# A change to a kernel

A Trainium2 kernel in raw Bass. Each change is traced through the code before it is run; then its result is given, and at the end why.

## The inputs

From the reference program:

~~~python
kernel_name = 'mk_flamingo_gated_d2_seqx_r4_a4b20e'
~~~

The reference program's inputs, by name, type and shape:

~~~text
x: float32 [16, 256, 256]
ctx_1024: float32 [16, 256, 256]
itok_BxSx2_0_63: int32 [16, 256, 2]
mask_Bx1xSxS2_ik1: int32 [16, 1, 256, 256]
g_xattn: float32 [2]
g_ffn: float32 [2]
L0_xattn_Wq: float32 [256, 256]
L0_xattn_bq: float32 [256]
L0_xattn_Wk: float32 [256, 256]
L0_xattn_bk: float32 [256]
L0_xattn_Wv: float32 [256, 256]
L0_xattn_bv: float32 [256]
L0_xattn_Wp: float32 [256, 256]
L0_xattn_bp: float32 [256]
L0_ffn_gate_w: float32 [8, 256]
L0_ffn_gate_bias: float32 [8]
L0_ffn_w1: float32 [8, 512, 256]
L0_ffn_w2: float32 [8, 256, 512]
L0_ffn_w3: float32 [8, 512, 256]
L0_ffn_sw1: float32 [512, 256]
L0_ffn_sw2: float32 [256, 512]
L0_ffn_sw3: float32 [512, 256]
L1_xattn_W_q: float32 [256, 1024]
L1_xattn_b_q: float32 [1024]
L1_xattn_W_k: float32 [256, 1024]
L1_xattn_b_k: float32 [1024]
L1_xattn_W_v: float32 [256, 1024]
L1_xattn_b_v: float32 [1024]
L1_xattn_W_o: float32 [1024, 256]
L1_xattn_b_o: float32 [256]
L1_ffn_clip_x: float32 [1]
L1_ffn_clip_down: float32 [1]
L1_ffn_w_gate: float32 [704, 256]
L1_ffn_w_up: float32 [704, 256]
L1_ffn_w_down: float32 [256, 704]
~~~

## The kernel

This version passes the check below. Parts that the changes do not touch are left out, as marked.

~~~python
import concourse.bass as bass
from concourse import mybir
from contextlib import ExitStack
import math
import numpy as np
F32 = mybir.dt.float32
F16 = mybir.dt.float16
BF16 = mybir.dt.bfloat16
I32 = mybir.dt.int32
U32 = mybir.dt.uint32
ACT = mybir.ActivationFunctionType
ALU = mybir.AluOpType
AX = mybir.AxisListType
B, S, D = 16, 256, 256
P = 128
TILES = B * S // P
KD = D // P
# ... lines 18 to 21 left out
    def __init__(self, sem, per, start=1):
        self.sem, self.per, self.start = sem, per, start
    def wait(self, eng, b, k):
        eng.wait_ge(self.sem, b * self.per + k + self.start)
class Chain:
    def __init__(self, sem, per):
        self.sem, self.per = sem, per
    def begin(self, b):
        self.b, self.k = b, 0
    def link(self, eng, ins):
        self.k += 1
        ins.then_inc(self.sem, 1)
        eng.wait_ge(self.sem, self.b * self.per + self.k)
    def end(self):
        assert self.k == self.per, (self.k, self.per)
class Scope:
    taken = []
    def __init__(self, nc, ctx, tag):
        self.nc, self.ctx, self.tag = nc, ctx, tag
    def sb(self, name, shape, dt=F32):
        return self.ctx.enter_context(self.nc.sbuf_tensor(f"{self.tag}_{name}", shape, dt))
    def ps(self, name, shape, dt=F32):
        return self.ctx.enter_context(self.nc.psum_tensor(f"{self.tag}_{name}", shape, dt))
    def sem(self, name):
        sem = self.nc.alloc_semaphore(f"{self.tag}_{name}")
        Scope.taken.append(sem)
        return sem
    def counter(self, name, per, start=1):
        sig = Counter(self.sem(name), per, start)
        if start:
            self.nc.sync.sem_inc(sig.sem, start)
        return sig
# ... lines 54 to 59 left out
def three_products(nc, out, a_hi, a_lo, b_hi, b_lo, chunks):
    n = 0
    last = None
    for kt in range(chunks):
        for a, b in ((a_hi, b_hi), (a_hi, b_lo), (a_lo, b_hi)):
            last = nc.tensor.matmul(out, a(kt), b(kt), start=(n == 0), stop=(n == 3 * chunks - 1))
            n += 1
    return last
# ... lines 68 to 116 left out
            def link(ins):
                ch.link(dve, ins)
# ... lines 119 to 153 left out
def layernorm_stats(nc, ctx, tag, X, st, mean, rstd, whole=False):
# ... lines 155 to 171 left out
            def link(ins):
                ch.link(dve, ins)
# ... lines 174 to 191 left out
def load_split(nc, ctx, tag, jobs, width, beside=None):
    s = Scope(nc, ctx, tag)
    NS = min(len(jobs), 4)
    stage = [s.sb(f"stage{i}", [P, width]) for i in range(NS)]
    loaded = [s.sem(f"loaded{i}") for i in range(NS)]
    hi_ready, lo_ready = s.sem("hi_ready"), s.sem("lo_ready")
# ... lines 198 to 243 left out
def attention0(nc, ctx, X, st, mean, rstd, ctxT_d, w_d, bias_d, consts):
# ... lines 245 to 251 left out
    W = {n: (s.sb(f"w{n}h", [P, KD * D], F16), s.sb(f"w{n}l", [P, KD * D], F16)) for n in "qkvp"}
# ... lines 253 to 335 left out
    with nc.Block() as block:
        @block.sync
        def _(sp):
            for i, n in enumerate("qkvp"):
                sp.dma_start(bias[:, i, :], bias_d[n].partition_broadcast(2)).then_inc(consts_in, 16)
            src = ctxT_d.rearrange("(k p) t -> p k t", p=P)
# ... lines 342 to 360 left out
        def _(pool):
# ... lines 362 to 375 left out
            def work(b, par):
# ... lines 377 to 379 left out
                def link(ins):
                    rope_steps.link(pool, ins)
                def rope(raw, stack, high, low, full, done):
# ... lines 383 to 396 left out
                    rows = stack[:].rearrange("p t h r -> p (t h) r")
# ... lines 398 to 411 left out
                def dots(which, stack, row, dot, done):
                    def go():
# ... lines 414 to 417 left out
                        rows, d = stack[:].rearrange("p t h r -> p (t h) r"), cr[:, which, :, :].rearrange("p t h -> p (t h)")
# ... lines 419 to 427 left out
        def _(pe):
            pe.wait_ge(cleared, CLEARED)
            pe.wait_ge(bias_steps, 4)
            def with_bias(out, which, a_hi, a_lo, j):
                n = "qkvp"[which]
                ts = slice(j * P, (j + 1) * P)
# ... lines 434 to 629 left out
        def _(dve):
# ... lines 631 to 641 left out
            def work(b, par):
# ... lines 643 to 690 left out
                def low():
                    o_hi.wait(dve, b, 1)
                    nc.vector.tensor_tensor(ol[:].rearrange("p k t -> p (k t)"), pG[:], oh[:].rearrange("p k t -> p (k t)"),
                                            ALU.subtract).then_inc(o_lo.sem, 1)
# ... lines 695 to 710 left out
def attention1(nc, ctx, X, XW, st, ctxT_d, mask_d, bias_d, consts, POS, GW, y_d):
# ... lines 712 to 747 left out
    rstd = [s.sb(f"rstd{i}", [P, 2]) for i in range(2)]
# ... lines 749 to 808 left out
    with nc.Block() as block:
        @block.sync
        def _(sp):
# ... lines 812 to 815 left out
            src = ctxT_d.rearrange("(k p) t -> p k t", p=P)
# ... lines 817 to 841 left out
        def _(pool):
# ... lines 843 to 863 left out
            def front(b, par):
# ... lines 865 to 867 left out
                def split(q):
# ... lines 869 to 874 left out
                    nc.gpsimd.tensor_tensor(KN[1][:, pr, :], k32[q % 2][:], KN[0][:, pr, :], ALU.subtract).then_inc(k_split.sem, 1)
# ... lines 876 to 892 left out
        def _(pe):
# ... lines 894 to 902 left out
            def front(b, par):
# ... lines 904 to 935 left out
                def values(n, kt):
# ... lines 937 to 942 left out
                    ts, cs = slice(j * P, (j + 1) * P), slice(half * 512, half * 512 + 512)
# ... lines 944 to 951 left out
            def back(b, par):
# ... lines 953 to 988 left out
                def project(p2):
# ... lines 990 to 992 left out
                    for j in range(2):
                        ts = slice(j * P, (j + 1) * P)
# ... lines 995 to 1005 left out
        def _(act):
            act.wait_ge(consts_in, 64)
            nc.scalar.activation(bvh[:], bvt[:], ACT.Copy).then_inc(folds, 1)
            nc.scalar.activation(bqk[:, 0, :], bqk[:, 0, :], ACT.Copy, scale=float(dh) ** -0.5).then_inc(folds, 1)
            act.wait_ge(folds, 2)
            def front(b, par):
                def context_high():
# ... lines 1013 to 1015 left out
                    nc.scalar.activation(ch[par][:], ctxin[:], ACT.Copy).then_inc(ctx_hi.sem, 1)
                def inputs():
                    f_full.wait(act, b, 1)
                    nc.scalar.activation(xh[:].rearrange("p k t -> p (k t)"), pF[par][:], ACT.Copy).then_inc(x_hi.sem, 1)
# ... lines 1020 to 1026 left out
                def values(n):
# ... lines 1028 to 1031 left out
                    nc.scalar.activation(VH[par][:, j, half * 512:half * 512 + 512], pF[(9 + n + par) % 2][:], ACT.Copy).then_inc(v_hi.sem, 1)
                return plan((0, context_high), (START, inputs), *[(QUERIES[2 * q + 1], lambda q=q: queries(q)) for q in range(4)],
                            *[(VALUES[2 * q + 1], lambda q=q: values(q)) for q in range(4)])
            def back(b, par):
# ... lines 1036 to 1042 left out
                def high(u):
# ... lines 1044 to 1047 left out
                    nc.scalar.activation(PH[p2 % 2][:, :, :, j * P:(j + 1) * P].rearrange("p a k q -> p (a k) q"),
                                         pT[u % 2][:].rearrange("p a k q -> p (a k) q"), ACT.Copy).then_inc(p_hi.sem, 1)
                def out_high(p2):
                    pv_full.wait(act, b, p2 + 1)
                    nc.scalar.activation(oh[p2 % 2][:], pO[:], ACT.Copy, scale=1.0 / LIFT).then_inc(o_hi.sem, 1)
# ... lines 1053 to 1057 left out
        def _(dve):
            dve.wait_ge(consts_in, 64)
            dve.wait_ge(folds, 2)
            nc.vector.tensor_tensor(bvl[:], bvt[:], bvh[:], ALU.subtract).then_inc(folded, 1)
# ... lines 1062 to 1064 left out
            def comb(b, par, turn):
                def link(ins):
                    comb_steps.link(dve, ins)
                def add(q):
# ... lines 1069 to 1075 left out
                    nc.vector.scalar_tensor_tensor(x, routed[par][q][:], GW[:, k, bass.ds(2 * b + j, 1)], x, ALU.mult, ALU.add).then_inc(combined.sem, 1)
# ... lines 1077 to 1096 left out
            def front(b, par):
# ... lines 1098 to 1105 left out
                def inputs():
                    x_hi.wait(dve, b, 1)
                    nc.vector.tensor_tensor(xl[:].rearrange("p k t -> p (k t)"), pF[par][:], xh[:].rearrange("p k t -> p (k t)"),
                                            ALU.subtract).then_inc(x_lo.sem, 1)
# ... lines 1110 to 1116 left out
                def queries(q):
                    q_hi.wait(dve, b, q + 1)
                    for a in range(2):
                        p2 = 2 * q + a
                        last = nc.vector.scalar_tensor_tensor(QN[1][:, p2, :], pF[(5 + q + par) % 2][:, a * S:(a + 1) * S], bqk[:, 0, p2:p2 + 1],
                                                              QN[0][:, p2, :], ALU.add, ALU.subtract)
                    last.then_inc(q_lo.sem, 1)
                def values(n):
                    j, half = n // 2, n % 2
                    cs = slice(half * 512, half * 512 + 512)
                    v_hi.wait(dve, b, n + 1)
                    nc.vector.tensor_tensor(VL[par][:, j, cs], pF[(9 + n + par) % 2][:], VH[par][:, j, cs], ALU.subtract).then_inc(v_lo.sem, 1)
# ... lines 1129 to 1131 left out
            def back(b, par):
# ... lines 1133 to 1138 left out
                def low(u):
                    p2, j = u // 2, u % 2
                    p_hi.wait(dve, b, u + 1)
                    f = "p a k q -> p (a k) q"
                    nc.vector.tensor_tensor(PL[p2 % 2][:, :, :, j * P:(j + 1) * P].rearrange(f), pT[u % 2][:].rearrange(f),
                                            PH[p2 % 2][:, :, :, j * P:(j + 1) * P].rearrange(f), ALU.subtract).then_inc(p_lo.sem, 1)
                def out_low(p2):
                    o_hi.wait(dve, b, p2 + 1)
                    nc.vector.scalar_tensor_tensor(ol[p2 % 2][:], pO[:], 1.0 / LIFT, oh[p2 % 2][:], ALU.mult, ALU.subtract).then_inc(o_lo.sem, 1)
# ... lines 1148 to 1158 left out
                    for j in range(2):
                        last = tile_stats(nc, X, st, 2 * b + j)
                    last.then_inc(measured.sem, 1)
                return {}, plan(*[(u, lambda u=u: maxima(u)) for u in range(UNITS)], *[(u + LAG_R, lambda u=u: inverse(u)) for u in range(UNITS)],
                            *[(u + LAG_T, lambda u=u: low(u)) for u in range(UNITS)],
                            *[(2 * p2 + LAG_PV, lambda p2=p2: out_low(p2)) for p2 in range(PAIRS)], (END, finish), (END + 1, statistics))
            batches(dve, comb, front, back)
            measured.wait(dve, B, 0)
# ... lines 1167 to 1175 stand in the diff
    stage = [s.sb(f"stage{i}", [P, KD * F0]) for i in range(NS)]
# ... lines 1177 to 1204 stand in the diff
            dve.wait_ge(gate_hi, 1)
            nc.vector.tensor_tensor(gwl[:], gin[:], gwh[:], ALU.subtract).then_inc(gate_lo, 1)
            def low(t):
                hi_ready.wait(dve, t, 1)
                nc.vector.tensor_tensor(row[t % NR][:, 1, :], xn[t % 2][:], row[t % NR][:, 0, :], ALU.subtract).then_inc(lo_ready.sem, 1)
            def keep(t):
                xt_full.wait(dve, t, 1)
                nc.vector.tensor_copy(XT[:, :, :, t * P:(t + 1) * P], pX[t % 2][:]).then_inc(xt_ready.sem, 1)
            low(0)
            for t in range(1, TILES):
                low(t)
# ... lines 1216 to 1218 left out
        def _(act):
            act.wait_ge(gate_in, 16)
            nc.scalar.activation(gwh[:], gin[:], ACT.Copy).then_inc(gate_hi, 1)
            def normalise(t):
                if t > 1:
                    lo_ready.wait(act, t, -1)
                nc.scalar.activation(xn[t % 2][:], X[:, t, :], ACT.Identity, bias=nb[:, t:t + 1], scale=rstd[:, t:t + 1]).then_inc(xn_ready.sem, 1)
            def high(t):
                xn_ready.wait(act, t, 1)
                if t >= NR:
# ... lines 1229 to 1259 stand in the diff
            def transposes(t):
                lo_ready.wait(pe, t, 1)
                if t > 1:
                    xt_ready.wait(pe, t, -1)
                for part in range(2):
                    for kt in range(KD):
                        last = nc.tensor.transpose(pX[t % 2][:, part, kt, :], row[t % NR][:, part, kt * P:(kt + 1) * P], consts[1][:])
# ... lines 1267 to 1283 stand in the diff
    BLOCKS, BT = TILES // 4, 4 * P
# ... lines 1285 to 1291 stand in the diff
    oh = [s.sb(f"oh{k}", TE) for k in range(TOPK)]
    w = s.sb("w", [P, TOPK, TILES])
    picked = s.sb("picked", TE, BF16)
    eidx = s.sb("eidx", TE)
    earlier, ones = s.sb("earlier", [P, P], BF16), s.sb("ones", [P, P], BF16)
    excl, tot = s.sb("excl", TE), s.sb("tot", TE)
    scan = (bi, cand)
    steps, more = s.sb("steps", [P, NE, TILES]), s.sb("more", [P, NE, TILES])
    tiles = s.sb("tiles", [P, NE])
    ends = [s.sb(f"ends{i}", [P, NE]) for i in range(2)]
    first = s.sb("first", [P, NE])
    posf = s.sb("posf", [P, TOPK, TILES])
    sid, tok, lane = s.sb("sid", [P, SLOT_TILES]), s.sb("tok", [P, TILES]), s.sb("lane", [P, P])
    ecmp, ef = pair[:].rearrange("p (s e) -> p s e", e=NE), s.sb("ef", [P, SLOT_TILES])
    stage = [s.sb(f"stage{q}", [P, KD * F0 // 2]) for q in range(2)]
# ... lines 1307 to 1309 left out
    eidx_i, steps_i = row_of(excl).bitcast(I32).rearrange("p (t e) -> p t e", e=NE), row_of(tot).bitcast(I32).rearrange("p (e t) -> p e t", e=NE)
    lane_i, sid_i, tok_i = whole_i[:, 0:P], whole_i[:, P:P + SLOT_TILES], whole_i[:, P + SLOT_TILES:P + SLOT_TILES + TILES]
    GROUP, MIDDLE = 4, 2048.0
    GROUPS = TOPK * TILES // GROUP
    inner, outer, rest = more[:, 0:2, :], more[:, 2:4, :], more[:, 4:6, :]
    where = [row_of(t).bitcast(F16).rearrange("p (g n) -> p g n", g=GROUP) for t in (excl, tot)]
    which = [row_of(t).bitcast(F16)[:, 0:GROUP * SLOT_TILES].rearrange("p (g n) -> p g n", g=GROUP) for t in (tmp, sc)]
    equal = row_of(steps).bitcast(F16)[:, 0:GROUP * SLOT_TILES].rearrange("p (g n) -> p g n", g=GROUP)
    pG, pU = [s.ps(f"pG{i}", [P, BT]) for i in range(2)], [s.ps(f"pU{i}", [P, BT]) for i in range(2)]
# ... lines 1319 to 1325 stand in the diff
    halves = [(src[:, q * src.shape[1] // 2:(q + 1) * src.shape[1] // 2, :], hi[:, q * F0:(q + 1) * F0], lo[:, q * F0:(q + 1) * F0])
# ... lines 1327 to 1340 stand in the diff
            nc.gpsimd.iota(eidx_i, pattern=[[0, TILES], [1, NE]], base=0, channel_multiplier=0).then_inc(iotas, 1)
            nc.gpsimd.iota(tok_i, pattern=[[P, TILES]], base=0, channel_multiplier=1).then_inc(iotas, 1)
            nc.gpsimd.iota(steps_i, pattern=[[0, NE], [P, TILES]], base=0, channel_multiplier=0).then_inc(iotas, 1)
            nc.gpsimd.iota(sid_i, pattern=[[1, SLOT_TILES]], base=0, channel_multiplier=0).then_inc(iotas, 1)
            nc.gpsimd.iota(lane_i, pattern=[[1, P]], base=0, channel_multiplier=0).then_inc(iotas, 1)
            nc.gpsimd.memset(earlier[:], 0.0).then_inc(iotas, 1)
            nc.gpsimd.memset(ones[:], 1.0).then_inc(iotas, 1)
            pool.wait_ge(iotas, 7)
            nc.gpsimd.affine_select(out=earlier[:], in_=earlier[:], compare_op=ALU.is_ge, fill=1.0, base=0,
# ... lines 1350 to 1356 stand in the diff
                n, m = g // FK, g % FK
                ts, fs = slice(n * BT, (n + 1) * BT), slice(m * P, (m + 1) * P)
                for bank, W, full, free in ((pG, W1, gate_full, silu_ready), (pU, W3, up_full, h_ready)):
                    if g > 1:
                        free.wait(pe, g, -1)
                    three_products(nc, bank[g % 2][:], lambda kt: W[0][:, NE, kt, fs], lambda kt: W[1][:, NE, kt, fs],
                                   lambda kt: XT[:, 0, kt, ts], lambda kt: XT[:, 1, kt, ts], KD).then_inc(full.sem, 1)
            def down(t):
                j = t % 4
                hl_ready.wait(pe, (t // 4 + 1) * FK, 0)
                if t > 1:
                    y_out.wait(pe, t, -1)
                js = slice(j * P, (j + 1) * P)
                three_products(nc, pY[t % 2][:], lambda k: hh[:, k, js], lambda k: hl[:, k, js],
                               lambda k: W2[0][:, NE, k, :], lambda k: W2[1][:, NE, k, :], FK).then_inc(y_full.sem, 1)
# ... lines 1372 to 1377 left out
            for g in range(STEPS):
                up(g)
                if 0 < g - IDS_AT <= GROUPS:
                    identities(g - IDS_AT - 1)
                if g == COUNT_AT:
# ... lines 1383 to 1392 left out
        def _(act):
            act.wait_ge(exp_in, 1)
            nc.scalar.activation(sc[:], tmp[:], ACT.Exp).then_inc(exp_out, 1)
            def silu(g):
                gate_full.wait(act, g, 1)
                if g:
                    h_ready.wait(act, g, 0)
                nc.scalar.activation(SG[:], pG[g % 2][:], ACT.Silu).then_inc(silu_ready.sem, 1)
            def high(g):
                n, m = g // FK, g % FK
                h_ready.wait(act, g, 1)
                if n:
                    y_full.wait(act, 4 * n, 0)
                nc.scalar.activation(hh[:, m, :], h[:], ACT.Copy).then_inc(hh_ready.sem, 1)
            def weight_high(n):
                src, hi, lo = halves[n]
                act.wait_ge(staged[n % 2], 16 * (n // 2 + 1))
# ... lines 1410 to 1418 stand in the diff
            ch = Chain(route_steps, 0)
            ch.begin(0)
            def link(ins):
                ch.link(dve, ins)
            def over_e(ap):
                return ap.unsqueeze(2).broadcast_to(TE)
            def flat(t):
# ... lines 1426 to 1429 left out
            def patterns(n):
                if n > 1:
                    dve.wait_ge(hot_used, n - 1)
                link(V.tensor_tensor(equal, sid[:].unsqueeze(1).broadcast_to([P, GROUP, SLOT_TILES]),
                                     pairs(outer, n).unsqueeze(2).broadcast_to([P, GROUP, SLOT_TILES]), ALU.is_equal))
                V.tensor_tensor(where[n % 2], lane[:].unsqueeze(1).broadcast_to([P, GROUP, P]),
                                pairs(inner, n).unsqueeze(2).broadcast_to([P, GROUP, P]), ALU.is_equal)
                link(V.tensor_tensor(which[n % 2], equal, pairs(tok, n).unsqueeze(2).broadcast_to([P, GROUP, SLOT_TILES]), ALU.mult))
# ... lines 1438 to 1450 stand in the diff
                link(V.reduce_sum(sm[:], sc[:], AX.X))
                link(V.reciprocal(sm[:], sm[:]))
                link(V.tensor_tensor(sc[:], sc[:], over_e(sm[:]), ALU.mult))
                link(V.tensor_tensor(bi, sc[:], gb[:].unsqueeze(1).broadcast_to(TE), ALU.add))
            def choose(k):
                link(V.reduce_max(mx[:], bi, AX.X))
                link(V.tensor_tensor(tmp[:], bi, over_e(mx[:]), ALU.is_equal))
                link(V.scalar_tensor_tensor(flat(cand), flat(eidx), -float(NE), flat(tmp), ALU.add, ALU.mult))
                link(V.tensor_reduce(mx[:], cand, AX.X, ALU.min))
                link(V.tensor_scalar(mx[:], mx[:], float(NE), None, ALU.add))
# ... lines 1461 to 1471 left out
            def running(pair):
                src, n = (tot, 0) if pair == 0 else (scan[1], 2)
                for sh in ((1, 2), (4, 8, 16))[pair]:
                    dst = scan[n % 2]
                    V.tensor_copy(dst[:, 0:sh, :], src[:, 0:sh, :])
                    link(V.tensor_tensor(dst[:, sh:, :], src[:, sh:, :], src[:, :TILES - sh, :], ALU.add))
                    src, n = dst, n + 1
            def expert_starts():
                incl = scan[0]
                link(V.tensor_tensor(more[:], incl[:, TILES - 1, :].unsqueeze(2).broadcast_to([P, NE, TILES]), steps[:], ALU.is_gt))
                link(V.reduce_sum(tiles[:], more[:], AX.X))
                src, n = tiles, 0
                for sh in (1, 2, 4):
                    dst = ends[n % 2]
                    V.tensor_copy(dst[:, 0:sh], src[:, 0:sh])
                    link(V.tensor_tensor(dst[:, sh:], src[:, sh:], src[:, :NE - sh], ALU.add))
                    src, n = dst, n + 1
                link(V.tensor_tensor(first[:], ends[0][:], tiles[:], ALU.subtract))
                link(V.tensor_scalar(first[:], first[:], float(P), None, ALU.mult))
            def positions():
                link(V.tensor_tensor(excl[:], excl[:], scan[0][:], ALU.add))
                link(V.tensor_tensor(excl[:], excl[:], tot[:], ALU.subtract))
                link(V.tensor_tensor(excl[:], excl[:], first[:].unsqueeze(1).broadcast_to(TE), ALU.add))
# ... lines 1495 to 1501 stand in the diff
                V.scalar_tensor_tensor(inner.rearrange("p k t -> p (k t)"), outer.rearrange("p k t -> p (k t)"), -float(P),
                                       posf[:].rearrange("p k t -> p (k t)"), ALU.mult, ALU.add).then_inc(placed, 1)
                dve.wait_ge(placed, 1)
            def expert_table():
                link(V.tensor_scalar(GW[:], w[:], gates[:, 2:3], None, ALU.mult))
                link(V.tensor_tensor(ecmp, sid[:].unsqueeze(2).broadcast_to([P, SLOT_TILES, NE]),
                                     ends[0][:].unsqueeze(1).broadcast_to([P, SLOT_TILES, NE]), ALU.is_ge))
                link(V.reduce_sum(ef[:], ecmp, AX.X))
                link(V.tensor_scalar(ef[:], ef[:], float(NE - 1), None, ALU.min))
                link(V.tensor_copy(ETAB[:], ef[0:1, :]))
# ... lines 1512 to 1520 stand in the diff
                    running(0)
                elif g == COUNT_AT + 2:
# ... lines 1523 to 1531 stand in the diff
            def hidden(g):
                up_full.wait(dve, g, 1)
                silu_ready.wait(dve, g, 1)
                if g:
                    hh_ready.wait(dve, g, 0)
                    hl_ready.wait(dve, g, 0)
                V.tensor_tensor(h[:], SG[:], pU[g % 2][:], ALU.mult).then_inc(h_ready.sem, 1)
            def low(g):
                n, m = g // FK, g % FK
                hh_ready.wait(dve, g, 1)
                if n:
                    y_full.wait(dve, 4 * n, 0)
                V.tensor_tensor(hl[:, m, :], h[:], hh[:, m, :], ALU.subtract).then_inc(hl_ready.sem, 1)
            def result(t):
                y_full.wait(dve, t, 1)
                V.scalar_tensor_tensor(X[:, t, :], pY[t % 2][:], gates[:, 2:3], X[:, t, :], ALU.mult, ALU.add).then_inc(y_out.sem, 1)
# ... lines 1548 to 1558 stand in the diff
            dve.wait_ge(hot_used, GROUPS)
            V.tensor_scalar(IDS[:], pI[:], MIDDLE, None, ALU.add)
def steps_of(eng, n, step):
    step(0, 0, lambda d: d // 4, True, False)
    with eng.Fori(0, n // 4 - 1) as i:
        for u in range(1, 5):
            step(i * 4 + u, u % 4, lambda d: i + (u + d) // 4, False, False)
    for st in range(n - 3, n):
        step(st, st % 4, lambda d: (st + d) // 4, False, st == n - 1)
def mlp_phase(nc, ctx, tag, n, W1, W3, W2, consts, routed, ahead):
    ident, ident16, gates = consts[0], consts[1], consts[7]
    s = Scope(nc, ctx, tag)
    SG, h = s.sb("SG", [P, F0]), s.sb("h", [P, F0])
    hh, hl = s.sb("hh", [P, FK, P], F16), s.sb("hl", [P, FK, P], F16)
    pG, pU, pH = s.ps("pG", [P, F0]), s.ps("pU", [P, F0]), s.ps("pH", [P, FK * P])
    pY = s.ps("pY", [P, D])
    gate_full, up_full = s.counter("gate_full", 1), s.counter("up_full", 1)
    silu_ready, h_ready = s.counter("silu_ready", 1), s.counter("h_ready", 1)
    ht_full, hh_ready, hl_ready = s.counter("ht_full", 1), s.counter("hh_ready", 1), s.counter("hl_ready", 1)
    y_full, y_out = s.counter("y_full", 1), s.counter("y_out", 1)
    if routed:
        IDS, ETAB, rows_d, y_d = routed
# ... lines 1581 to 1584 left out
        pX = s.ps("pX", [P, 2, KD, P], F16)
        idx_ready = s.counter("idx_ready", 1)
        gathered = [s.counter(f"gathered{i}", 16, start=0) for i in range(4)]
        stored = [s.counter(f"stored{i}", 16) for i in range(4)]
        xt_full, xt_ready = s.counter("xt_full", 1), s.counter("xt_ready", 1)
    if ahead:
        XW, next_w_d = ahead
        stage = [s.sb(f"stage{i}", [P, KD * F0]) for i in range(2)]
        staged = [s.sem(f"staged{i}") for i in range(2)]
# ... lines 1594 to 1596 left out
        def columns(j, part):
            return XW[:, 2 * (j // 2) + part, (j % 2) * KD * F0:(j % 2 + 1) * KD * F0]
        def next_load(eng, j):
            src = next_w_d["qkvo"[j // 2]].rearrange("(k p) n -> p k n", p=P)
            k = src.shape[1] // 2
            eng.dma_start(stage[j % 2][:].rearrange("p (k n) -> p k n", k=k), src[:, (j % 2) * k:(j % 2 + 1) * k, :]).then_inc(staged[j % 2], 16)
    with nc.Block() as block:
        if routed:
            @block.gpsimd
            def _(pool):
                def next_low(j):
                    pool.wait_ge(next_hi, j + 1)
                    nc.gpsimd.tensor_tensor(columns(j, 1), stage[j % 2][:], columns(j, 0), ALU.subtract).then_inc(next_lo, 1)
                def gather(st, q):
                    nc.gpsimd.tensor_copy(idx[q][:], IDS[:, bass.ds(st, 1)]).then_inc(idx_ready.sem, 1)
                    idx_ready.wait(pool, st, 1)
                    nc.gpsimd.nop(nofuse=True)
                    nc.gpsimd.indirect_dma_start(out=xg[q][:].rearrange("p a d -> p (a d)"), out_offset=None, in_=rows_d,
# ... lines 1615 to 1626 left out
            def _(sp):
                yv = y_d.rearrange("(s p) d -> s p d", p=P)
                with sp.Fori(0, n // 4) as i:
                    for q in range(4):
                        st = i * 4 + q
                        y_out.wait(sp, st, 1)
                        sp.dma_start(yv[bass.ds(st, 1), :, :].rearrange("a p d -> (a p) d"), yb[q][:]).then_inc(stored[q].sem, 16)
                for q in range(4):
                    stored[q].wait(sp, n // 4, 0)
        @block.tensor
        def _(pe):
# ... lines 1638 to 1648 left out
            def down(st):
                e = expert(st)
                hl_ready.wait(pe, st, 1)
                y_out.wait(pe, st, 0)
                three_products(nc, pY[:], lambda k: hh[:, k, :], lambda k: hl[:, k, :],
                               lambda k: W2[0][:, e, k, :].rearrange("p a n -> p (a n)"),
                               lambda k: W2[1][:, e, k, :].rearrange("p a n -> p (a n)"), FK).then_inc(y_full.sem, 1)
            def step(st, q, turn, first, last_one):
                if routed:
# ... lines 1658 to 1662 left out
                    src = xt[q % 2]
# ... lines 1664 to 1667 left out
                for out, W, full, free in ((pG, W1, gate_full, silu_ready), (pU, W3, up_full, h_ready)):
                    free.wait(pe, st, 0)
                    three_products(nc, out[:], ah, al, lambda kt: W[0][:, e, kt, :].rearrange("p a n -> p (a n)"),
                                   lambda kt: W[1][:, e, kt, :].rearrange("p a n -> p (a n)"), KD).then_inc(full.sem, 1)
                if not first:
                    down(st - 1)
                h_ready.wait(pe, st, 1)
                hl_ready.wait(pe, st, 0)
# ... lines 1676 to 1682 left out
        def _(act):
            def step(st, q, turn, first, last_one):
                gate_full.wait(act, st, 1)
                h_ready.wait(act, st, 0)
                nc.scalar.activation(SG[:], pG[:], ACT.Silu).then_inc(silu_ready.sem, 1)
                ht_full.wait(act, st, 1)
                nc.scalar.activation(hh[:].rearrange("p k t -> p (k t)"), pH[:], ACT.Copy).then_inc(hh_ready.sem, 1)
            def next_high(j):
# ... lines 1691 to 1693 left out
                act.wait_ge(staged[j % 2], 16 * (j // 2 + 1))
                nc.scalar.activation(columns(j, 0), stage[j % 2][:], ACT.Copy).then_inc(next_hi, 1)
            if ahead:
# ... lines 1697 to 1699 left out
                for j, (i0, i1) in enumerate(SPANS):
# ... lines 1701 to 1710 left out
        def _(dve):
# ... lines 1712 to 1714 left out
            def result(st, q, it):
                y_full.wait(dve, st, 1)
                stored[q].wait(dve, it, 0)
                nc.vector.tensor_copy(yb[q][:], pY[:]).then_inc(y_out.sem, 1)
            def step(st, q, turn, first, last_one):
                if routed:
                    if first:
                        xt_copy(0, 0)
                    if not last_one:
                        up_full.wait(dve, st, 0)
                        xt_copy(st + 1, q + 1)
                up_full.wait(dve, st, 1)
                silu_ready.wait(dve, st, 1)
                ht_full.wait(dve, st, 0)
                nc.vector.tensor_tensor(h[:], SG[:], pU[:], ALU.mult).then_inc(h_ready.sem, 1)
                if not first:
                    result(st - 1, (q - 1) % 4, turn(-1))
                hh_ready.wait(dve, st, 1)
                nc.vector.tensor_tensor(hl[:].rearrange("p k t -> p (k t)"), pH[:], hh[:].rearrange("p k t -> p (k t)"),
                                        ALU.subtract).then_inc(hl_ready.sem, 1)
                if last_one:
                    result(st, q, turn(0))
            steps_of(dve, n, step)
            y_out.wait(dve, n, 0)
def moe(nc, ctx, X, XW, mean, rstd, w_d, gw_d, gb_d, next_w_d, consts, scratch, POS, GW):
    rows_d, y_d = scratch
    s = Scope(nc, ctx, "mo")
    W = {n: tuple(s.sb(f"{n}{part}", [P, NE + 1, FK if n == "w2" else KD, D if n == "w2" else F0], F16) for part in "hl")
         for n in ("w1", "w3", "w2")}
    XT = XW[:].rearrange("p (s k h) n -> p s k (h n)", s=2, k=KD)
# ... lines 1745 to 1758 stand in the diff
IT = -(-I1 // P)
LASTROWS = I1 - (IT - 1) * P
BLK = 512
QMAX = 127.0
def quant_weights(nc, ctx, wg_d, wu_d, wd_d, WG, WU, WD, sg, su, WDS, consts):
    ident, identb = consts[0], consts[2]
    s = Scope(nc, ctx, "qw")
    nat = [s.sb(f"nat{i}", [P, IT, D]) for i in range(2)]
# ... lines 1767 to 1774 left out
    pW = [s.ps(f"pW{i}", [P, KD, 4 * P], BF16) for i in range(2)]
    pD = s.ps("pD", [P, KD * P])
    loaded, padded, steps, ready, full, out = (s.sem(x) for x in ("loaded", "padded", "steps", "ready", "full", "out"))
    with nc.Block() as block:
        @block.sync
        def _(sp):
            for n, src in ((0, wg_d), (1, wu_d)):
                sp.dma_start(nat[n][:, 0:IT - 1, :], src[0:(IT - 1) * P, :].rearrange("(m p) d -> p m d", p=P)).then_inc(loaded, 16)
                sp.wait_ge(padded, n + 1)
                sp.dma_start(nat[n][0:LASTROWS, IT - 1, :], src[(IT - 1) * P:I1, :]).then_inc(loaded, 16)
# ... lines 1785 to 1791 left out
        def _(dve):
# ... lines 1793 to 1796 left out
            for src, m, r, sc, dst, cols in ((nat[0], mx[0], rv[0], sg, q[0], IT), (nat[1], mx[1], rv[1], su, q[1], IT),
                                             (natd, mxd, rvd, mxd, qd, KD)):
                ch.link(dve, V.tensor_reduce(m[:], src[:], AX.X, ALU.max, apply_absolute_value=True))
                ch.link(dve, V.tensor_scalar(sc[:], m[:], 1.0 / QMAX, None, ALU.mult))
                ch.link(dve, V.reciprocal(r[:], sc[:]))
                for i in range(cols):
                    ch.link(dve, V.tensor_scalar(src[:, i, :], src[:, i, :], r[:, i:i + 1], QMAX, ALU.mult, ALU.min))
                ch.link(dve, V.tensor_scalar(src[:], src[:], -QMAX - 1.0, ROUND, ALU.max, ALU.add))
                V.tensor_scalar(dst[:], src[:], ROUND, None, ALU.subtract).then_inc(ready, 1)
# ... lines 1806 to 1810 left out
        def _(pe):
# ... lines 1812 to 1822 left out
            for m0 in (0, 3):
                pe.wait_ge(out, n - 1)
                for m in range(m0, m0 + 3):
                    rows = min(P, I1 - m * P)
# ... lines 1827 to 1833 left out
        def _(act):
            n = 0
            for W in (WG, WU):
                for m0 in (0, 4):
                    w = min(4, IT - m0)
                    act.wait_ge(full, n + 1)
                    nc.scalar.activation(W[:, :, m0 * P:(m0 + w) * P], pW[n % 2][:, :, 0:w * P], ACT.Copy).then_inc(out, 1)
                    n += 1
            for m0 in (0, 3):
                act.wait_ge(full, n + 1)
                for m in range(m0, m0 + 3):
                    rows = min(P, I1 - m * P)
# ... lines 1846 to 1851 left out
def ffn1(nc, ctx, X, mean, rstd, w_d, clip_d, out_d, consts):
# ... lines 1853 to 1868 left out
    def scale_steps(name, which, col):
        row, top = s.sb(f"{name}row", [1, P]), s.sb(f"{name}top", [1, 1])
# ... lines 1871 to 1887 left out
    with ExitStack() as c2:
# ... lines 1889 to 1897 left out
        s.ctx = c2
        col_ready, scale_pe, scale_dve = scale_steps("a", 0, mcol[:])
        s.ctx = keep
        nc.all_engine_barrier()
        with nc.Block() as block:
            @block.sync
            def _(sp):
                sp.dma_start(clip[:, 0:1], clip_d[0].partition_broadcast(P)).then_inc(clip_in, 16)
                sp.dma_start(clip[:, 1:2], clip_d[1].partition_broadcast(P)).then_inc(clip_in, 16)
# ... lines 1907 to 1911 left out
            def _(act):
# ... lines 1913 to 1919 left out
                def keep(n, q):
                    xt_full.wait(act, n, 1)
                    nc.scalar.activation(XQT[:, :, bass.ts(n, BLK)], pX[q][:], ACT.Copy).then_inc(xt_out.sem, 1)
# ... lines 1923 to 1973 left out
    with ExitStack() as c2:
# ... lines 1975 to 1981 left out
        silu, h_ready, maxed = s2.counter("silu", IT), s2.counter("h_ready", IT), s2.counter("maxed", IT)
        with nc.Block() as block:
# ... lines 1984 to 1997 left out
            def _(act):
                act.wait_ge(scales, 2)
                with act.Fori(0, NBLK) as n:
                    for m in range(IT):
                        rows = min(P, I1 - m * P)
                        g_full.wait(act, n, m + 1)
                        h_ready.wait(act, n, max(m - 1, 0))
                        nc.scalar.activation(SG[m % 2][0:rows, :], pG[m % 2][0:rows, :], ACT.Silu, scale=sgx[0:rows, m:m + 1]).then_inc(silu.sem, 1)
            @block.vector
            def _(dve):
# ... lines 2008 to 2012 left out
                def largest(n, m):
                    h_ready.wait(dve, n, m + 1)
                    V.tensor_reduce(hmx[:, bass.ds(n, 1), m], HT[:, bass.ds(n, 1), m, :].rearrange("p a t -> p (a t)"), AX.X, ALU.max,
                                    apply_absolute_value=True).then_inc(maxed.sem, 1)
                with dve.Fori(0, NBLK) as n:
                    for m in range(IT):
                        rows = min(P, I1 - m * P)
                        u_full.wait(dve, n, m + 1)
                        silu.wait(dve, n, m + 1)
                        V.scalar_tensor_tensor(HT[0:rows, bass.ds(n, 1), m, :].rearrange("p a t -> p (a t)"), pU[m % 2][0:rows, :],
                                               sux[0:rows, m:m + 1], SG[m % 2][0:rows, :], ALU.mult, ALU.mult).then_inc(h_ready.sem, 1)
# ... lines 2024 to 2028 left out
    with ExitStack() as c2:
# ... lines 2030 to 2035 left out
        hq_ready, y_full, scaled, added = s2.counter("hq_ready", 1), s2.counter("y_full", 2), s2.counter("scaled", 2), s2.counter("added", 2)
        stored = s2.sem("stored")
        keep = s.ctx
        s.ctx = c2
        col_ready, scale_pe, scale_dve = scale_steps("b", 1, hcol[:])
        s.ctx = keep
        nc.all_engine_barrier()
        with nc.Block() as block:
            @block.vector
            def _(dve):
# ... lines 2046 to 2051 left out
                def round_block(n, q):
                    hq = HQ[q][:].rearrange("p m t -> p (m t)")
                    rounded.wait(dve, n, 1)
                    if not isinstance(n, int):
                        y_full.wait(dve, n, -2)
# ... lines 2057 to 2089 left out
            def _(pe):
                scale_pe(pe)
                with pe.Fori(0, NBLK // 2) as i:
                    for q in range(2):
                        n = i * 2 + q
                        hq_ready.wait(pe, n, 1)
                        for half in range(2):
                            scaled.wait(pe, n, 0)
                            for j in range(2):
                                t = 2 * half + j
                                for m in range(IT):
                                    rows = min(P, I1 - m * P)
# ... lines 2102 to 2111 left out
def network(nc, out_d, scratch, x_d, ctxT_d, itok_d, mask_d, g_x_d, g_f_d, w0, b0, wm, gate_w_d, gate_b_d, w1, b1, wf, clip_d):
    with ExitStack() as ctx:
        s = Scope(nc, ctx, "g")
        X = s.sb("X", [P, TILES, D])
        consts = (s.sb("ident", [P, P]), s.sb("ident16", [P, P], F16), s.sb("identb", [P, P], BF16), s.sb("is0", [P, 1]),
                  s.sb("not0", [P, 1]), None, None, s.sb("gates", [P, 4]))
        POS, GW = s.sb("POS", [P, TOPK, TILES], U32), s.sb("GW", [P, TOPK, TILES])
        st, mean, rstd = s.sb("st", [P, TILES, 6]), s.sb("mean", [P, TILES]), s.sb("rstd", [P, TILES])
# ... lines 2120 to 2131 left out
        with ExitStack() as c2:
            XW = Scope(nc, c2, "xw").sb("XW", [P, 8, TILES * P // 2], F16)
# ... lines 2134 to 2143 left out
def kernel(**inputs):
# ... lines 2145 to 2166 left out
    w1 = {n: given(f"w1{n}", v[f"L1_xattn_W_{n}"]) for n in "qkvo"}
# ... lines 2168 to 2170 left out
    scratch = (nc.dram_tensor("rows", [B * S, 2 * D], F16, kind="Internal").ap(),
# ... lines 2172 to 2176 left out
~~~

## The check

Each version is built for the chip and then run in the instruction-level simulator with its race detector on. The run must end, and the outputs must be finite and agree with the reference within bounds. A version can fail by a data race, a semaphore race, a deadlock, NaN or inf, wrong values, a read of memory that it has not written, or a refusal by the build. The simulator fills memory that was never written with NaN and refuses most reads of bytes that still belong to an earlier tile.

## Change 1, to the kernel above

~~~diff
--- before.py
+++ after.py
@@ -1167,9 +1167,9 @@
 NE, TOPK, F0 = 8, 2, 512
 FK = F0 // P
 SLOT_TILES = TOPK * TILES + NE
-def moe_router(nc, ctx, X, mean, rstd, XT, gw_d, rows_d, L, consts, jobs):
+def moe_router(nc, ctx, X, mean, rstd, XT, gw_d, gb_d, gb, rows_d, L, consts, jobs):
     s = Scope(nc, ctx, "mr")
-    NS, NR = 4, 4
+    NS, NR, NL, PIECE = 4, 4, 3, F0 // 2
     xn = [s.sb(f"xn{i}", [P, D]) for i in range(2)]
     row = [s.sb(f"row{i}", [P, 2, D], F16) for i in range(NR)]
     nb = s.sb("nb", [P, TILES])
@@ -1177,28 +1177,50 @@
     gin = s.sb("gin", [P, KD, NE])
     gwh, gwl = s.sb("gwh", [P, KD, NE], F16), s.sb("gwl", [P, KD, NE], F16)
     pX = [s.ps(f"pX{i}", [P, 2, KD, P], F16) for i in range(2)]
-    pL = [s.ps(f"pL{i}", [P, NE]) for i in range(2)]
+    pL = [s.ps(f"pL{i}", [P, NE]) for i in range(NL)]
     xn_ready, hi_ready, lo_ready = s.counter("xn_ready", 1), s.counter("hi_ready", 1), s.counter("lo_ready", 1)
     xt_full, xt_ready, l_full, l_out = s.counter("xt_full", 1), s.counter("xt_ready", 1), s.counter("l_full", 1), s.counter("l_out", 1)
     stored = [s.counter(f"stored{i}", 16) for i in range(NR)]
     nb_ready = s.sem("nb_ready")
     gate_in, gate_hi, gate_lo = s.sem("gate_in"), s.sem("gate_hi"), s.sem("gate_lo")
+    gb_in = s.sem("gb_in")
     staged, w_hi, w_lo = [s.sem(f"staged{i}") for i in range(NS)], s.sem("w_hi"), s.sem("w_lo")
+    PIECES = KD * F0 // PIECE
     rows = rows_d.rearrange("(t p) d -> t p d", p=P)
     nc.all_engine_barrier()
     with nc.Block() as block:
         @block.sync
         def _(sp):
             sp.dma_start(gin[:], gw_d.rearrange("(k p) n -> p k n", p=P)).then_inc(gate_in, 16)
-            for j, (src, hi, lo) in enumerate(jobs):
+            sp.dma_start(gb[:], gb_d.partition_broadcast(P)).then_inc(gb_in, 16)
+            def load(j):
+                src, hi, lo = jobs[j]
                 if j >= NS:
-                    sp.wait_ge(w_lo, j - NS + 1)
+                    sp.wait_ge(w_lo, PIECES * (j - NS + 1))
                 sp.dma_start(stage[j % NS][:].rearrange("p (a b) -> p a b", a=src.shape[1]), src).then_inc(staged[j % NS], 16)
+            def store(t):
+                lo_ready.wait(sp, t, 1)
+                sp.dma_start(rows[t, :, :], row[t % NR][:].rearrange("p a d -> p (a d)")).then_inc(stored[t % NR].sem, 16)
+            for j in range(NS):
+                load(j)
+            for t in range(TILES):
+                store(t)
+                if t % 4 == 3 and NS + t // 4 < len(jobs):
+                    load(NS + t // 4)
+            sp.wait_ge(gb_in, 16)
+            for q in range(NR):
+                stored[q].wait(sp, TILES // NR, 0)
         @block.gpsimd
         def _(pool):
             for j, (src, hi, lo) in enumerate(jobs):
-                pool.wait_ge(w_hi, j + 1)
-                nc.gpsimd.tensor_tensor(lo, stage[j % NS][:], hi, ALU.subtract).then_inc(w_lo, 1)
+                pool.wait_ge(staged[j % NS], 16 * (j // NS + 1))
+                for a in range(PIECES):
+                    cols = slice(a * PIECE, (a + 1) * PIECE)
+                    nc.gpsimd.tensor_copy(hi[:, cols], stage[j % NS][:, cols]).then_inc(w_hi, 1)
+                for a in range(PIECES):
+                    cols = slice(a * PIECE, (a + 1) * PIECE)
+                    pool.wait_ge(w_hi, PIECES * j + a + 1)
+                    nc.gpsimd.tensor_tensor(lo[:, cols], stage[j % NS][:, cols], hi[:, cols], ALU.subtract).then_inc(w_lo, 1)
         @block.vector
         def _(dve):
             nc.vector.scalar_tensor_tensor(nb[:], mean[:], -1.0, rstd[:], ALU.mult, ALU.mult).then_inc(nb_ready, 1)
@@ -1229,31 +1251,21 @@
                     stored[t % NR].wait(act, t // NR, 0)
                     xt_full.wait(act, t, 1 - NR)
                 nc.scalar.activation(row[t % NR][:, 0, :], xn[t % 2][:], ACT.Copy).then_inc(hi_ready.sem, 1)
-            def store(t):
-                lo_ready.wait(act, t, 1)
-                nc.scalar.dma_start(rows[t, :, :], row[t % NR][:].rearrange("p a d -> p (a d)")).then_inc(stored[t % NR].sem, 16)
             def logits(t):
                 l_full.wait(act, t, 1)
-                nc.scalar.activation(L[:, t, :], pL[t % 2][:], ACT.Copy).then_inc(l_out.sem, 1)
-            def weight_high(j):
-                src, hi, lo = jobs[j]
-                act.wait_ge(staged[j % NS], 16 * (j // NS + 1))
-                nc.scalar.activation(hi, stage[j % NS][:], ACT.Copy).then_inc(w_hi, 1)
+                nc.scalar.activation(L[:, t, :], pL[t % NL][:], ACT.Copy).then_inc(l_out.sem, 1)
             act.wait_ge(nb_ready, 1)
             normalise(0)
             high(0)
             normalise(1)
             high(1)
             for t in range(TILES):
-                store(t)
-                if t < len(jobs):
-                    weight_high(t)
                 if t + 2 < TILES:
                     normalise(t + 2)
                     high(t + 2)
-                logits(t)
-            for q in range(NR):
-                stored[q].wait(act, TILES // NR, 0)
+                if t:
+                    logits(t - 1)
+            logits(TILES - 1)
         @block.tensor
         def _(pe):
             pe.wait_ge(gate_lo, 1)
@@ -1267,17 +1279,17 @@
                 last.then_inc(xt_full.sem, 1)
             def logits(t):
                 xt_ready.wait(pe, t, 1)
-                if t > 1:
-                    l_out.wait(pe, t, -1)
+                if t >= NL:
+                    l_out.wait(pe, t, 1 - NL)
                 ts = slice(t * P, (t + 1) * P)
-                three_products(nc, pL[t % 2][:], lambda kt: XT[:, 0, kt, ts], lambda kt: XT[:, 1, kt, ts],
+                three_products(nc, pL[t % NL][:], lambda kt: XT[:, 0, kt, ts], lambda kt: XT[:, 1, kt, ts],
                                lambda kt: gwh[:, kt, :], lambda kt: gwl[:, kt, :], KD).then_inc(l_full.sem, 1)
             transposes(0)
             for t in range(1, TILES):
                 transposes(t)
                 logits(t - 1)
             logits(TILES - 1)
-def moe_shared(nc, ctx, X, XT, W1, W3, W2, consts, gb_d, L, POS, GW, ETAB, IDS, jobs):
+def moe_shared(nc, ctx, X, XT, W1, W3, W2, consts, gb, L, POS, GW, ETAB, IDS, jobs):
     ident, gates = consts[0], consts[7]
     s = Scope(nc, ctx, "ms")
     TE = [P, TILES, NE]
@@ -1285,7 +1297,6 @@
     STEPS = BLOCKS * FK
     SG, h = s.sb("SG", [P, BT]), s.sb("h", [P, BT])
     hh, hl = s.sb("hh", [P, FK, BT], F16), s.sb("hl", [P, FK, BT], F16)
-    gb = s.sb("gb", [P, NE])
     mx, sm = s.sb("mx", [P, TILES]), s.sb("sm", [P, TILES])
     sc, tmp, pair = s.sb("sc", TE), s.sb("tmp", TE), s.sb("pair", [P, SLOT_TILES * NE])
     bi, cand = (pair[:, q * TILES * NE:(q + 1) * TILES * NE].rearrange("p (t e) -> p t e", e=NE) for q in range(2))
@@ -1319,7 +1330,7 @@
     pY = [s.ps(f"pY{i}", [P, D]) for i in range(2)]
     pC = s.ps("pC", [P, 512])
     pI = s.ps("pI", [P, SLOT_TILES])
-    gb_in, iotas, route_steps, exp_in, exp_out = s.sem("gb_in"), s.sem("iotas"), s.sem("route_steps"), s.sem("exp_in"), s.sem("exp_out")
+    iotas, route_steps, exp_in, exp_out = s.sem("iotas"), s.sem("route_steps"), s.sem("exp_in"), s.sem("exp_out")
     counts_in, counted, placed = s.sem("counts_in"), s.sem("counted"), s.sem("placed")
     hot_ready, hot_used = s.sem("hot_ready"), s.sem("hot_used")
     staged, w_hi, w_lo = [s.sem(f"staged{q}") for q in range(2)], s.sem("w_hi"), s.sem("w_lo")
@@ -1327,14 +1338,13 @@
               for src, hi, lo in jobs for q in range(2)]
     gate_full, up_full, silu_ready, h_ready = (s.counter(n, 1) for n in ("gate_full", "up_full", "silu_ready", "h_ready"))
     hh_ready, hl_ready, y_full, y_out = (s.counter(n, 1) for n in ("hh_ready", "hl_ready", "y_full", "y_out"))
-    COUNT_AT, IDS_AT = 3, 11
+    COUNT_AT, IDS_AT = 4, 13
     with nc.Block() as block:
         @block.sync
         def _(sp):
-            sp.dma_start(gb[:], gb_d.partition_broadcast(P)).then_inc(gb_in, 16)
             for n, (src, hi, lo) in enumerate(halves):
                 if n > 1:
-                    sp.wait_ge(w_lo, n - 1)
+                    sp.wait_ge(w_lo, 2 * (n - 1))
                 sp.dma_start(stage[n % 2][:].rearrange("p (a b) -> p a b", a=src.shape[1]), src).then_inc(staged[n % 2], 16)
         @block.gpsimd
         def _(pool):
@@ -1350,7 +1360,8 @@
                                     pattern=[[-1, P]], channel_multiplier=1).then_inc(iotas, 1)
             for n, (src, hi, lo) in enumerate(halves):
                 pool.wait_ge(w_hi, n + 1)
-                nc.gpsimd.tensor_tensor(lo, stage[n % 2][:], hi, ALU.subtract).then_inc(w_lo, 1)
+                for cols in (slice(0, F0 // 2), slice(F0 // 2, F0)):
+                    nc.gpsimd.tensor_tensor(lo[:, cols], stage[n % 2][:, cols], hi[:, cols], ALU.subtract).then_inc(w_lo, 1)
         @block.tensor
         def _(pe):
             def up(g):
@@ -1410,9 +1421,11 @@
                 nc.scalar.activation(hi, stage[n % 2][:], ACT.Copy).then_inc(w_hi, 1)
             for g in range(STEPS):
                 silu(g)
-                for n in range(2 * g, min(2 * g + 2, len(halves))):
-                    weight_high(n)
+                if g and 2 * g - 2 < len(halves):
+                    weight_high(2 * g - 2)
                 high(g)
+                if g and 2 * g - 2 < len(halves):
+                    weight_high(2 * g - 1)
         @block.vector
         def _(dve):
             V = nc.vector
@@ -1438,13 +1451,13 @@
                 dve.sem_inc(hot_ready, 1)
             def softmax_in():
                 dve.wait_ge(iotas, 8)
-                dve.wait_ge(gb_in, 16)
                 link(V.reduce_max(mx[:], L[:], AX.X))
                 V.tensor_tensor(tmp[:], L[:], over_e(mx[:]), ALU.subtract).then_inc(exp_in, 1)
                 link(V.tensor_copy(eidx[:], eidx_i))
-                link(V.tensor_scalar(tok[:], tok_i, MIDDLE, None, ALU.subtract))
-                link(V.tensor_copy(sid[:], sid_i))
-                link(V.tensor_copy(lane[:], lane_i))
+            def numbers():
+                V.tensor_scalar(tok[:], tok_i, MIDDLE, None, ALU.subtract)
+                V.tensor_copy(sid[:], sid_i)
+                V.tensor_copy(lane[:], lane_i)
                 link(V.tensor_copy(steps[:], steps_i))
             def softmax_out():
                 dve.wait_ge(exp_out, 1)
@@ -1495,7 +1508,8 @@
                 for k in range(TOPK):
                     link(V.tensor_tensor(tmp[:], oh[k][:], excl[:], ALU.mult))
                     link(V.reduce_sum(posf[:, k, :], tmp[:], AX.X))
-                link(V.tensor_copy(POS[:], posf[:]))
+            def places():
+                V.tensor_copy(POS[:], posf[:])
                 link(V.tensor_scalar(rest, posf[:], 1.0 / P, (P - 1) / (2.0 * P), ALU.mult, ALU.subtract))
                 link(V.tensor_scalar(rest, rest, ROUND, None, ALU.add))
                 link(V.tensor_scalar(outer, rest, ROUND, None, ALU.subtract))
@@ -1512,9 +1526,12 @@
             def routing(g):
                 if g == 0:
                     softmax_out()
+                elif g == 1:
                     choose(0)
-                elif g == 1:
+                elif g == 2:
                     choose(1)
+                elif g == 3:
+                    numbers()
                 elif g == COUNT_AT:
                     counts()
                 elif g == COUNT_AT + 1:
@@ -1523,9 +1540,11 @@
                     running(1)
                 elif g == COUNT_AT + 3:
                     expert_starts()
-                elif g == COUNT_AT + 4:
+                elif g == COUNT_AT + 5:
                     positions()
                 elif g == COUNT_AT + 6:
+                    places()
+                elif g == COUNT_AT + 7:
                     expert_table()
                 elif 0 <= g - IDS_AT < GROUPS:
                     patterns(g - IDS_AT)
@@ -1548,11 +1567,11 @@
             softmax_in()
             for g in range(STEPS):
                 hidden(g)
-                routing(g)
+                low(g)
                 if g >= FK and g % FK == 0:
                     for t in range(g - 4, g):
                         result(t)
-                low(g)
+                routing(g)
             for t in range(TILES - 4, TILES):
                 result(t)
             y_out.wait(dve, TILES, 0)
@@ -1745,14 +1764,15 @@
     L = s.sb("L", [P, TILES, NE])
     ETAB = s.sb("ETAB", [1, SLOT_TILES], I32)
     IDS = s.sb("IDS", [P, SLOT_TILES], U32)
+    gb = s.sb("gb", [P, NE])
     flat = "p k n -> p (k n)"
     NOW = 9
     jobs = [(w_d[n][e].rearrange("(k p) n -> p k n", p=P), W[n][0][:, e, :, :].rearrange(flat), W[n][1][:, e, :, :].rearrange(flat))
             for e in (NE, *range(NE)) for n in ("w1", "w3", "w2")]
     with ExitStack() as c2:
-        moe_router(nc, c2, X, mean, rstd, XT, gw_d, rows_d, L, consts, jobs[:NOW])
+        moe_router(nc, c2, X, mean, rstd, XT, gw_d, gb_d, gb, rows_d, L, consts, jobs[:NOW])
     with ExitStack() as c2:
-        moe_shared(nc, c2, X, XT, W["w1"], W["w3"], W["w2"], consts, gb_d, L, POS, GW, ETAB, IDS, jobs[NOW:])
+        moe_shared(nc, c2, X, XT, W["w1"], W["w3"], W["w2"], consts, gb, L, POS, GW, ETAB, IDS, jobs[NOW:])
     with ExitStack() as c2:
         mlp_phase(nc, c2, "me", SLOT_TILES, W["w1"], W["w3"], W["w2"], consts, (IDS, ETAB, rows_d, y_d), (XW, next_w_d))
 I1 = 704
~~~

### Trace

1. Hunks in order.
 - Router head: takes `gb_d, gb`; `NL=3`, `PIECE=256`; a third `pL` bank; `gb_in`; `PIECES`.
 - Router sync: loads `gb`, interleaves weight loads with the row stores, and ends with the `gb_in` and `stored` waits.
 - Router pool: makes `hi` and `lo` in 4 pieces; `w_hi` and `w_lo` count 4 per job.
 - Router act: loses the stores and weight copies; logits lag by one tile over `pL[t % NL]`.
 - Router PE: `l_out` wait becomes `1 - NL`.
 - Shared: `gb` and its DMA leave; `COUNT_AT, IDS_AT = 4, 13`; `w_lo` counts 2 per half; act moves `weight_high`.
 - Shared DVE: `numbers()` and `places()` are split off, routing steps are renumbered, and the body order becomes hidden, low, results, routing.
 - `moe`: allocates `gb` in the outer scope.

2. Router weights. Each `hi` has KD*F0 = 1024 columns, so PIECES = 1024/256 = 4. Job 0: copies raise `w_hi` to 1..4 and the `lo` pieces wait 1..4. Job 8: copies raise it to 33..36 and the waits are 33..36. Could a `lo` piece read an uncopied `hi`? Piece a waits `PIECES * j + a + 1`, the count its own copy brings, with all increments from the one engine. Stage reuse: `load(4)` waits `w_lo` >= 4, all of job 0; `load(8)` waits 20, all of job 4. Each `lo` follows its copy, so both readers are done. The copy is SBUF to SBUF, which GpSimd may do (the Trainium skill, "GPSIMD Engine Reference"), and a wait between the dependent Pool instructions is present.

3. Router sync. TILES = 16*256/128 = 32. Loads 0..3 go first without waits; then at t = 3, 7, 11, 15, 19 loads 4..8 are issued. Could a load's wait block a store for ever? The pool waits only on `staged` and its own `w_hi`, and the jobs that a load waits for were loaded earlier in sync's stream, so `w_lo` reaches the awaited count without any store that stands behind the load. The last waits, `stored[q].wait(sp, 8, 0)`, need 8*16+16 = 144, which is the start value plus eight stores. This closes.

4. Router logits. `l_out.wait(pe, t, -2)` needs t-2+1 = t-1, which is the start 1 plus t-2 reads, so reads 0..t-3 are done. Bank `pL[t % 3]` was last used by t-3. At t = 3 it needs 2, so read 0 is done. At t = 31 it needs 30, so reads 0..28 are done. Act in trip t issues `normalise(t+2)`, which needs `low(t)`, and `high(t+2)`, which needs the store and transposes of t-2, then `logits(t-1)`. PE reaches `logits(t-1)` after `transposes(t)`, which needs `low(t)`, produced from `high(t)` of trip t-2. Trip t depends on nothing act issues later. Five PSUM tensors fit where the shared phase holds eight.

5. `gb`. It is written by the router's DMA; `sp.wait_ge(gb_in, 16)` closes it on sync before the block ends. The shared phase also reads `L` on DVE at its start with no printed wait of its own, so the block boundary carries that order. `gb` takes the same route and lives in the outer scope, so its bytes stay.

6. Shared weights. There are 27 - 9 = 18 jobs, so 36 halves. Act at trip g does halves 2g-2 and 2g-1: g = 1 gives 0, 1; g = 18 gives 34, 35; STEPS = 8*4 = 32 covers them. `sp.wait_ge(w_lo, 2 * (n - 1))` at n = 2 needs 2, both pieces of half 0. Pool waits `w_hi` n+1. No cycle among sp, act and pool.

7. Shared DVE, new body order. Trip g runs `hidden(g)`, `low(g)`, then, if g >= 4 and g % 4 == 0, `result(t)` for t in g-4..g-1, then routing. Trips 0..3: n = 0, so `low` skips its `y_full` wait, and no result is due. They close once act's `high(g)` runs, which has no `y_full` wait either while n is 0.

8. Trip g = 4: n = 4 // FK = 1. Does `low(4)` wait for something that only the following results can release? `low` has `y_full.wait(dve, 4 * n, 0)`: the threshold is 4+0+1 = 5. `y_full` starts at 1 and only `down(t)` increments it, so `down(0)` to `down(3)` must all have finished. `low(4)` also has `hh_ready.wait(dve, g, 1)`, and act's `high(4)` stands behind `y_full.wait(act, 4 * n, 0)`, again 5.

9. PE side of the same wait. `down(t)` has `if t > 1: y_out.wait(pe, t, -1)`, since `pY` has two banks. `down(0)` and `down(1)` run, bringing `y_full` to 3. `down(2)` needs `y_out` >= 2-1+1 = 2. `y_out` starts at 1, and its increment in the shared phase is `result(t)`, so `result(0)` must have run.
 `result(0)` is first issued on DVE at g = 4, in the loop `for t in range(g - 4, g)`, which now stands after `low(4)`. In the removed order the results stood before `low(g)`, which released `down(2)` and `down(3)`.

10. Could something else break the ring? PE's placing of the `down` calls is in left-out lines, but wherever they stand `down(2)` cannot pass its printed wait. DVE takes its stream in order, so `result(0)` cannot overtake `low(4)`. Act is held at `high(4)`. The ring is: `low(4)` waits for `down(2)`, `down(2)` for `result(0)`, and `result(0)` is behind `low(4)`. `y_full` stays at 3 against 5. Timing plays no part in it.

11. Remaining routing moves. `numbers()` now runs at g = 3, after both `choose` calls, and reads `tok_i`, `sid_i`, `lane_i` inside `whole_i`, whose backing buffer is in left-out lines. A clobber there cannot be settled; it would give wrong numbers. `steps_i` lies over `tot`; what `counts` at g = 4 writes is left out, but `numbers()` precedes it. `patterns` starts at g = 13 and reads `tok`, `sid` and `lane`, all made at g = 3. GROUPS = 2*32/4 = 16, so the last is g = 28, below 32. `places()` at g = 10 follows `positions()` at g = 9, and `expert_table()` runs at 11.

12. Weighing. The router, the `gb` move and the weight counts close. The ring of steps 8 to 10 is certain on every schedule and is met at the fifth trip of the shared phase, before any output is written. The possible `whole_i` clobber could only show in results that are never reached. The forecast is a deadlock among VectorE, TensorE and ScalarE at `low(4)`, `down(2)` and `high(4)`.

Verdict before the run: it deadlocks (chance of passing: 2 in 100).

### Result

The version failed with a semaphore race.

~~~text
SemaphoreRace: Activation (I-6013) waits for semaphore $139 ms_gate_full >= 2, which can be met by SP (I-4831) (incremented it to 1), PE (I-5040) (incremented it to 2) and also by PE (I-5040) (incremented it to 2), PE (I-5052) (incremented it to 3): on hardware the wait may pass after either.
~~~

## Trying a fix

Activation's wait for ms_gate_full >= 2 is `gate_full.wait(act, g, 1)` in silu(0). The count should be SP's start increment plus PE's up(0). But up(0) and up(1) have no free wait, so PE's two increments can meet it without SP's. Formerly SP issued the gb DMA after its start increments, DVE waited for `gb_in` and raised `exp_in`, and Activation waited for that. Removing the DMA and wait from the shared phase cut this order. A barrier before the block orders all its counters, as the router's does.

Steps 8 to 10 of the trace hold as a hidden deadlock: results must precede `low(g)`. PE's count likely stands before its `down` calls in trip 4, while `counts()` now follows the results. `COUNT_AT` = 5 avoids that trip.

~~~diff
--- before.py
+++ after.py
@@ -1339,5 +1339,6 @@
     gate_full, up_full, silu_ready, h_ready = (s.counter(n, 1) for n in ("gate_full", "up_full", "silu_ready", "h_ready"))
     hh_ready, hl_ready, y_full, y_out = (s.counter(n, 1) for n in ("hh_ready", "hl_ready", "y_full", "y_out"))
-    COUNT_AT, IDS_AT = 4, 13
+    COUNT_AT, IDS_AT = 5, 13
+    nc.all_engine_barrier()
     with nc.Block() as block:
         @block.sync
@@ -1568,8 +1569,8 @@
             for g in range(STEPS):
                 hidden(g)
-                low(g)
                 if g >= FK and g % FK == 0:
                     for t in range(g - 4, g):
                         result(t)
+                low(g)
                 routing(g)
             for t in range(TILES - 4, TILES):
~~~

The barrier puts every start increment before the first wait. Results before `low(g)` release `down(2)` and `down(3)`, and routing still follows `low(g)`. With `COUNT_AT` = 5, `expert_table()` runs at 12, before `patterns(0)` at 13, and the last pattern stays at 28. The remaining risks are the left-out buffer behind `whole_i`, which the `choose` calls might overwrite before `numbers()`, and the unseen place of PE's `down` calls. Passing is more likely than not. Chance of passing: 77 in 100.

The patched version passed the check.

The run confirms the barrier and the new order together; the patched version was not run on a chip. For the check the barrier cures the race, but it adds more order than needed: all engines meet, GpSimd too, where only SP's start increments needed placing. `COUNT_AT` = 5 rests on a guess at left-out PE lines; no run shows a need for it, and it moves the count one trip further on, from the 3 of the first version and the 4 of the change to 5.

## Why change 1 failed

The rule comes from the message: one `wait_ge` must not be reachable by different sets of increments. An uncounted increment is safe when it is ordered after the wait or after the counted ones; here PE's next increment is ordered after its own first one, but not after SP's.

By the code's arithmetic the ambiguity cannot let this wait pass too early: a late SP increment leaves the count one low, so the wait passes later, after one more increment of the same PE, with `up(0)` already complete. No chip run shows it.

On a chip. Only the checker objects to this; by the code and the pages no harm to the result on a chip follows (not run).

The trace in hindsight. Step 5 stopped short. It followed the bytes of `gb` ("so its bytes stay") and left the order of the reads of `L` and `gb` to the block boundary, which holds in the patched version too. It never listed what the removed `dve.wait_ge(gb_in, 16)` also ordered: the SP increments of all eight counters. Step 9 wrote "`y_out` starts at 1" without asking which engine makes that start. The printed `counter` with `self.nc.sync.sem_inc`, the absence of a barrier in the printed lines between the counters and `with nc.Block()` in `moe_shared`, and Activation's first wait `act.wait_ge(exp_in, 1)` would have shown it.

Step 12's statement that the `gb` move closes is false for the same reason, and its ranking falls with it: I-6013 is the wait of g = 0, ahead of g = 4. Step 3 also has a wrong number: `s.counter(f"stored{i}", 16)` starts at 1, so the last waits need 8*16+1 = 129, not 144; eight stores bring exactly that, and the waits still close.

The ring of steps 8 to 10 follows from the printed waits, but was not run, since the check stopped earlier. The patched version does not have it, because it puts `result(t)` before `low(g)` again.

To carry over. When a DMA and the wait on it leave a phase, list everything its issuing engine did before it, start increments of counters included, and check that each first wait on those counters is still ordered after them, or that every increment which the wait does not count is ordered after the wait or after all the increments that it counts.
